# A change to a kernel

A Trainium2 kernel in Tile for eight cores. Each change is traced through the code before it is run; then its result is given, and at the end why.

## The inputs

From the reference program:

~~~python
kernel_name = 'mk_recurrent_d2_jaxref_r8_484435'
~~~

The reference program's inputs, by name, type and shape, before any split over the cores:

~~~text
L0_attn_x: bfloat16 [16, 256, 128]
L0_attn_W_qkv: bfloat16 [128, 384]
L0_attn_W_out: bfloat16 [128, 128]
L0_ffn_wg: bfloat16 [128, 8]
L0_ffn_W1: bfloat16 [8, 128, 512]
L0_ffn_b1: bfloat16 [8, 512]
L0_ffn_W2: bfloat16 [8, 512, 128]
L0_ffn_b2: bfloat16 [8, 128]
L1_attn_Wq: bfloat16 [128, 128]
L1_attn_Wk: bfloat16 [128, 128]
L1_attn_Wv: bfloat16 [128, 128]
L1_attn_Wo: bfloat16 [128, 128]
L1_attn_bo: bfloat16 [128]
L1_attn_denom_bias: bfloat16 [1, 16, 1, 1]
L1_ffn_cn_w1: bfloat16 [128, 128]
L1_ffn_cn_b1: bfloat16 [128]
L1_ffn_cn_w2: bfloat16 [128, 64]
L1_ffn_cn_b2: bfloat16 [64]
L1_ffn_cn_w3: bfloat16 [64, 32]
L1_ffn_cn_b3: bfloat16 [32]
L1_ffn_cn_w4: bfloat16 [32, 1]
L1_ffn_cn_b4: bfloat16 [1]
L1_ffn_gc_w1: bfloat16 [128, 64]
L1_ffn_gc_b1: bfloat16 [64]
L1_ffn_gc_w2: bfloat16 [64, 32]
L1_ffn_gc_b2: bfloat16 [32]
L1_ffn_gc_w3: bfloat16 [32, 1]
L1_ffn_gc_b3: bfloat16 [1]
L1_ffn_adaptive_range: bfloat16 [1]
~~~

## The kernel

This version passes the check below.

~~~python
import numpy as np
import ml_dtypes
from concourse import mybir
import concourse.bass as bass
BF = mybir.dt.bfloat16
F32 = mybir.dt.float32
FR = mybir.dt.float32r
A = mybir.AluOpType
ACT = mybir.ActivationFunctionType
X = mybir.AxisListType.X
NEG = -1e30
def input_shard_spec():
    return {"L0_attn_x": (("core_a", "core_b", "hbm"), None, None)}
def _tables():
    bf = ml_dtypes.bfloat16
    i = np.arange(128)
    m0 = np.where((i[None] <= i[:, None]) & (i[None] > i[:, None] - 32), 0.0, NEG)
    m1 = np.where(i[None] <= i[:, None], 0.0, NEG)
    def rows(m):
        return np.tile(m.reshape(4, 32, 128).transpose(1, 0, 2).reshape(32, 512), (4, 1))
    r = np.arange(32)
    atp = np.tile(np.where((i[None] >= 96) & (i[None] - 96 > r[:, None]), 0.0, NEG), (4, 1))
    i32 = np.tile(np.eye(32), (4, 1))
    rr, ch = i % 32, i // 32
    le, gt = r[:, None] <= rr[None], r[:, None] > rr[None]
    ma = np.where(ch % 2 == 0, le, gt)
    mb1 = np.where(ch % 2 == 1, le, gt)
    mb0 = mb1 & (ch != 0)
    ma, mb0, mb1 = [np.tile(np.where(m, 0.0, NEG), (4, 1)) for m in (ma, mb0, mb1)]
    eye = np.eye(128)
    ust = (i[:, None] < i[None]).astype(float)
    ones = np.ones((128, 128))
    lsel = np.zeros((128, 4, 128))
    for g in range(4):
        for j in range(4):
            lsel[32 * g + 8 * j, j] = 1
            lsel[32 * g + 8 * j + 1, j] = 1
    tm = np.zeros((128, 128))
    tm[:, 0:32] = eye[:, 64:96]
    tm[:, 32:64] = -eye[:, 96:128]
    tm[:, 64:96] = -eye[:, 0:32]
    tm[:, 96:128] = eye[:, 32:64]
    parts = dict(eye=eye, i32=i32, ma=ma, mb0=mb0, mb1=mb1, atp=atp, lsel=lsel.reshape(128, 512), at0=rows(m0),
                 ust=ust, ones=ones, tm=tm, as1=rows(m1.T), at1=rows(m1))
    off, o = {}, 0
    for k, v in parts.items():
        off[k] = (o, o + v.shape[1])
        o += v.shape[1]
    big = np.concatenate(list(parts.values()), 1).astype(bf)
    p = np.arange(128)
    jm = ((p[:, None] % 32) // 8 == np.arange(4)[None]).astype(np.float32)
    desc = np.tile((8.0 - np.arange(8))[None], (128, 1))
    small = np.concatenate([jm, jm * 8 ** -0.5, desc], 1).astype(np.float32)
    lt = (np.arange(8)[None] < np.arange(8)[:, None]).astype(np.float32)
    return big, off, small, lt
def kernel(tc, ins, outs):
    nc = tc.nc
    big, off, small, ltn = _tables()
    bigd = nc.inline_tensor(big)
    smalld = nc.inline_tensor(small)
    ltd = nc.inline_tensor(ltn)
    ET = mybir.EngineType
    pid = nc.sync.partition_id()
    with tc.tile_pool(name="c", bufs=1) as cp, tc.tile_pool(name="w", bufs=2) as wp, \
            tc.tile_pool(name="ps", bufs=1, space=bass.MemoryType.PSUM) as pp, \
            tc.manual_schedule(engines={ET.PE, ET.Activation, ET.DVE, ET.Pool, ET.SP}):
        nc.scalar.preload_act_table_set("natural_log_exp_and_others")
        x = cp.tile([128, 4, 128], BF, name="x")
        nc.sync.dma_start(x[:], ins["L0_attn_x"].rearrange("b t d -> (b t) d").rearrange("(n p) d -> p n d", p=128))
        wqkv = cp.tile([128, 384], BF, name="wqkv")
        nc.scalar.dma_start(wqkv[:], ins["L0_attn_W_qkv"][:, :])
        cb = cp.tile([128, big.shape[1]], BF, name="cb")
        NE = off["as1"][0]
        nc.sync.dma_start(cb[:, 0:NE], bigd[:, 0:NE])
        sm = cp.tile([128, 16], F32, name="sm")
        nc.scalar.dma_start(sm[:], smalld[:, :])
        wgb = cp.tile([128, 8], BF, name="wgb")
        nc.scalar.dma_start(wgb[:], ins["L0_ffn_wg"][:, :])
        C = {k: cb[:, a:b] for k, (a, b) in off.items()}
        jm = sm[:, 0:4]
        desc = sm[:, 8:16]
        wout = cp.tile([128, 128], BF, name="wout")
        nc.scalar.dma_start(wout[:], ins["L0_attn_W_out"][:, :])
        lt = cp.tile([128, 8], F32, name="lt")
        nc.sync.dma_start(lt[:], ltd[bass.ds(pid, 1), :].partition_broadcast(128))
        w1 = cp.tile([128, 8, 512], BF, name="w1")
        nc.sync.dma_start(w1[:], ins["L0_ffn_W1"].rearrange("e d f -> d e f"))
        b1r = cp.tile([8, 512], BF, name="b1r")
        nc.sync.dma_start(b1r[:], ins["L0_ffn_b1"][:, :])
        w2 = cp.tile([128, 8, 4, 128], BF, name="w2")
        nc.sync.dma_start(w2[:], ins["L0_ffn_W2"].rearrange("e (f c) d -> f e c d", c=4))
        b2r = cp.tile([1, 1024], BF, name="b2r")
        nc.sync.dma_start(b2r[:], ins["L0_ffn_b2"].rearrange("e d -> (e d)").unsqueeze(0))
        nc.sync.dma_start(cb[:, NE:], bigd[:, NE:])
        w4 = {}
        for n in ("Wk", "Wq", "Wv", "Wo"):
            w4[n] = cp.tile([128, 128], BF, name="l1" + n)
            nc.sync.dma_start(w4[n][:], ins["L1_attn_" + n][:, :])
        bo = cp.tile([1, 128], BF, name="bo")
        nc.sync.dma_start(bo[:], ins["L1_attn_bo"][:].unsqueeze(0))
        db = cp.tile([128, 16], BF, name="db")
        nc.sync.dma_start(db[:], ins["L1_attn_denom_bias"].rearrange("a h b c -> (a b c) h").partition_broadcast(128))
        cw = {}
        bcols = cp.tile([128, 16], BF, name="bcols")
        nc.gpsimd.memset(bcols[:], 0.0)
        bidx = {}
        for pre, dims in (("cn", [(128, 128), (128, 64), (64, 32), (32, 1)]), ("gc", [(128, 64), (64, 32), (32, 1)])):
            for li, (a, b) in enumerate(dims):
                nm = f"{pre}_w{li + 1}"
                t = cp.tile([a, b], BF, name=nm)
                nc.sync.dma_start(t[:], ins["L1_ffn_" + nm][:, :])
                cw[nm] = t
                bn = f"{pre}_b{li + 1}"
                ci = len(bidx)
                bidx[bn] = ci
                src = ins["L1_ffn_" + bn][:]
                if b == 1:
                    nc.sync.dma_start(bcols[:, ci:ci + 1], src.unsqueeze(0).partition_broadcast(128))
                else:
                    nc.sync.dma_start(bcols[0:b, ci:ci + 1], src.unsqueeze(1))
        nc.sync.dma_start(bcols[:, 7:8], ins["L1_ffn_adaptive_range"][:].unsqueeze(0).partition_broadcast(128))
        epsc = cp.tile([128, 1], F32, name="epsc")
        nc.gpsimd.memset(epsc[:], 1e-5)
        wqr = cp.tile([128, 256], FR, name="wqr")
        nc.gpsimd.tensor_copy(wqr[:], wqkv[:, 0:256])
        eyef = cp.tile([128, 128], F32, name="eyef")
        nc.gpsimd.tensor_copy(eyef[:], C["eye"])
        qE = cp.tile([128, 4, 192], FR, name="qE")
        qF = cp.tile([128, 2, 18, 32], FR, name="qF")
        nc.gpsimd.memset(qE[:, :, 64:128].bitcast(F32), 0.0)
        nc.gpsimd.memset(qF[:, :, 0:1, :].bitcast(F32), 0.0)
        for i in range(3):
            nc.gpsimd.memset(qF[:, :, 5 * i + 3:5 * i + 6, :].bitcast(F32), 0.0)
        nmz = []
        for i in range(4):
            z = cp.tile([128, 128], BF, name=f"nm_{i}")
            nc.gpsimd.memset(z[:], 0.0)
            nmz.append(z)
        va0 = cp.tile([128, 4, 16, 9], BF, name="va0")
        nc.gpsimd.memset(va0[:, :, :, 8:9], 1.0)
        va1 = cp.tile([128, 4, 16, 9], BF, name="va1")
        nc.gpsimd.memset(va1[:, :, :, 8:9], 1.0)
        wgf = cp.tile([128, 8], F32, name="wgf")
        nc.gpsimd.tensor_copy(wgf[:], wgb[:])
        ptp = []
        for i in range(2):
            z = cp.tile([128, 16, 128], BF, name=f"ptp{i}")
            nc.gpsimd.memset(z[:].rearrange("p a b -> p (a b)").bitcast(F32), 0.0)
            ptp.append(z)
        def PS(tag, dt=F32, shape=(128, 512), bufs=1):
            return pp.tile(list(shape), dt, name=tag, bufs=bufs)
        def MM():
            return PS("mm")
        def MMB():
            return pp.tile([128, 1024], BF, name="mm", bufs=1)
        mm = nc.tensor.matmul
        B32 = lambda ap: ap.unsqueeze(1).broadcast_to([32, 4, 32])
        i32 = C["i32"]
        def merge(*lanes):
            flat = []
            for lane in lanes:
                f = []
                for ops, fin in lane:
                    for i, o in enumerate(ops):
                        f.append((o, fin if i == len(ops) - 1 else None))
                flat.append(f)
            n = max(len(f) for f in flat)
            pos = [0] * len(flat)
            for i in range(n):
                for k, f in enumerate(flat):
                    while pos[k] < len(f) and pos[k] * n <= i * len(f):
                        o, fin = f[pos[k]]
                        pos[k] += 1
                        o()
                        if fin:
                            fin()
        def layernorm(src, dst, pfx, act):
            st = cp.tile([128, 4, 6], F32, name=pfx + "st")
            mv = cp.tile([128, 4, 2], F32, name=pfx + "mv")
            rs = cp.tile([128, 4], F32, name=pfx + "rs")
            for t in range(4):
                nc.vector.bn_stats(st[:, t, :], src[:, t, :])
            for t in range(4):
                nc.vector.bn_aggr(mv[:, t, :], st[:, t, :])
            nc.scalar.activation(rs[:], mv[:, :, 1], ACT.Ln, bias=epsc[:])
            nc.scalar.activation(rs[:], rs[:], ACT.Exp, scale=-0.5)
            for t in range(4):
                nc.vector.tensor_scalar(dst[:, t, :], src[:, t, :], mv[:, t, 0:1], rs[:, t:t + 1], A.subtract, A.mult)
        def st_task(L, t, kb, kind, g, km, q, nmT, pt, tag="ST", bufs=3):
            G = slice(32 * g, 32 * g + 32)
            tp = (32 * g, 0)
            nq = 32 if kind == "p" else 128
            h = {}
            def sv():
                if "s" not in h:
                    h["s"] = PS(tag, bufs=bufs)
                return h["s"][:, 0:4 * nq].rearrange("p (j k) -> p j k", j=4)
            def qj(j):
                mm(sv()[:, j, :], lhsT=km[G, j, kb * 128:kb * 128 + 128], rhs=q(G, t, nq), start=(j == 0), stop=False, tile_position=tp, skip_group_check=True)
            def mk(c):
                if kind == "p":
                    mm(sv(), lhsT=C["atp"][G, :], rhs=B32(i32[G, :]), start=False, stop=False, tile_position=tp, skip_group_check=True)
                else:
                    mm(sv()[:, :, 32 * c:32 * c + 32], lhsT=C[f"at{L}"][G, c * 128:(c + 1) * 128], rhs=B32(i32[G, :]), start=False, stop=False, tile_position=tp, skip_group_check=True)
            def nj(j):
                mm(sv()[:, j, :], lhsT=C["lsel"][G, j * 128:(j + 1) * 128], rhs=nmT[G, 0:nq], start=False, stop=(j == 3), tile_position=tp, skip_group_check=True)
            ops = [(lambda j=j: qj(j)) for j in range(4)]
            ops += [(lambda c=c: mk(c)) for c in range({"p": 1, "d": 4, "f": 0}[kind])]
            ops += [(lambda j=j: nj(j)) for j in range(4)]
            def fin():
                nc.scalar.activation(pt[:, 4 * g:4 * g + 4, 0:nq], sv(), ACT.Exp)
            return ops, fin
        def nm_T(nm):
            nt = MMB()
            nc.tensor.transpose(nt[:, 0:128], nm[:], C["eye"])
            nmT = wp.tile([128, 128], BF, name="nmT", bufs=4)
            nc.vector.tensor_copy(nmT[:], nt[:, 0:128])
            return nmT
        def pv_phase(t, pts, va, edb, oT):
            pv = PS("pv", shape=(128, 16, 9))
            for h in range(16):
                for bi, (pt, kb) in enumerate(pts):
                    mm(pv[:, h, :], lhsT=pt[:, h, :], rhs=va[:, kb, h, :], start=(bi == 0), stop=(bi == len(pts) - 1))
            rc = wp.tile([128, 16], F32, name="rc")
            if edb is not None:
                nc.vector.tensor_tensor(rc[:], pv[:, :, 8], edb[:], A.add)
                nc.vector.reciprocal(rc[:], rc[:])
            else:
                nc.vector.reciprocal(rc[:], pv[:, :, 8])
            o = wp.tile([128, 16, 8], BF, name="o")
            nc.vector.tensor_tensor(o[:], pv[:, :, 0:8], rc[:].unsqueeze(2).broadcast_to([128, 16, 8]), A.mult)
            def tail():
                ot = MMB()
                nc.tensor.transpose(ot[:, 0:128], o[:].rearrange("p h d -> p (h d)"), C["eye"])
                nc.scalar.activation(oT[:, t * 128:t * 128 + 128], ot[:, 0:128], ACT.Copy)
            return tail
        xn = cp.tile([128, 4, 128], F32, name="xn")
        layernorm(x, xn, "a", True)
        xf = cp.tile([128, 512], F32, name="xf")
        xr = cp.tile([128, 512], FR, name="xr")
        xb = cp.tile([128, 512], BF, name="xb")
        tps = PS("ST", bufs=3)
        for t in range(4):
            nc.tensor.transpose(tps[:, t * 128:(t + 1) * 128], xn[:, t, :], eyef[:])
        nc.vector.tensor_copy(xr[:], tps[:])
        nc.scalar.activation(xf[:], tps[:], ACT.Copy)
        nc.gpsimd.tensor_copy(xb[:], xf[:])
        km0 = cp.tile([128, 4, 512], FR, name="km0")
        kp = PS("ST", bufs=3)
        mm(kp[:], lhsT=wqr[:, 128:256], rhs=xr[:], start=True, stop=True)
        qp = PS("ST", bufs=3)
        mm(qp[:], lhsT=wqr[:, 0:128], rhs=xr[:], start=True, stop=True)
        SC = 8 ** -0.5
        for j in (0, 1):
            nc.vector.tensor_scalar(km0[:, j, :], kp[:], jm[:, j:j + 1], None, A.mult)
        for j in (2, 3):
            nc.scalar.activation(km0[:, j, :], kp[:], ACT.Copy, scale=jm[:, j:j + 1])
        nc.scalar.activation(qE[:].rearrange("p t (u k) -> p t u k", k=64)[:, :, 0:3:2, :], qp[:].rearrange("p (t u k) -> p t u k", u=2, k=64), ACT.Copy, scale=SC)
        qpb = qp[:].rearrange("p (b c k) -> p b c k", b=2, k=32)
        for i in range(3):
            nc.vector.tensor_scalar(qF[:, :, 5 * i + 1:5 * i + 3, :], qpb[:, :, 2 * i + 1:2 * i + 3, :], SC, None, A.mult)
        nc.vector.tensor_scalar(qF[:, :, 16:17, :], qpb[:, :, 7:8, :], SC, None, A.mult)
        mx0 = cp.tile([128, 4, 16], F32, name="mx0")
        def s0_task(b, g):
            G = slice(32 * g, 32 * g + 32)
            tp = (32 * g, 0)
            h = {}
            def out(tl, ab):
                if "s" not in h:
                    h["s"] = PS("S", bufs=3)
                return h["s"][:].rearrange("p (t j a k) -> p t j a k", t=2, j=4, a=2)[:, tl, :, ab, :]
            def op(tl, ab, lhsT, rhs, st, sp):
                mm(out(tl, ab), lhsT=lhsT, rhs=rhs, start=st, stop=sp, tile_position=tp, skip_group_check=True)
            ops = []
            for tl in range(2):
                t = 2 * b + tl
                K = lambda c: km0[G, :, b * 256 + c * 32:b * 256 + c * 32 + 32]
                F = lambda p0: qF[G, b, p0:p0 + 4, :]
                c0 = 4 * tl
                seq = [(0, qE[G, t, 0:128], K(c0)), (0, qE[G, t, 64:192], K(c0 + 2)), (0, C["ma"][G, :], B32(i32[G, :])),
                       (1, F(10 * tl), K(c0 + 1)), (1, F(10 * tl + 3), K(c0 + 3))]
                if tl:
                    seq.append((1, F(7), K(3)))
                seq.append((1, C[f"mb{tl}"][G, :], B32(i32[G, :])))
                for ab in range(2):
                    ss = [z for z in seq if z[0] == ab]
                    for i, z in enumerate(ss):
                        ops.append(lambda tl=tl, z=z, st=(i == 0), sp=(i == len(ss) - 1): op(tl, z[0], z[1], z[2], st, sp))
            def fin():
                nc.vector.tensor_reduce(mx0[:, 2 * b:2 * b + 2, 4 * g:4 * g + 4], h["s"][:].rearrange("p (t j k) -> p t j k", t=2, j=4), X, A.max)
            return ops, fin
        def nm0(t):
            nc.vector.tensor_scalar(nmz[t][:].rearrange("p (h e) -> p h e", e=8)[:, :, 0], mx0[:, t, :], -1.0, None, A.mult)
            return nm_T(nmz[t])
        q0 = lambda G, t, nq: qE[G, t, 0:32] if nq == 32 else qE[G, t, :].rearrange("p (u k) -> p u k", k=64)[:, 0:3:2, :]
        oT0 = cp.tile([128, 512], BF, name="oT0")
        merge([s0_task(0, 0), s0_task(0, 2)], [s0_task(0, 1), s0_task(0, 3)])
        vp = PS("ST", bufs=3)
        for t in range(4):
            mm(vp[:, t * 128:(t + 1) * 128], lhsT=xb[:, t * 128:(t + 1) * 128], rhs=wqkv[:, 256:384], start=True, stop=True)
        nc.scalar.activation(va0[:, :, :, 0:8], vp[:].rearrange("p (t h d) -> p t h d", t=4, h=16), ACT.Copy)
        lg = PS("pv", shape=(128, 4, 8))
        for t in range(4):
            mm(lg[:, t, :], lhsT=xf[:, t * 128:(t + 1) * 128], rhs=wgf[:], start=True, stop=True)
        nmT = {0: nm0(0), 1: nm0(1)}
        lgs = cp.tile([128, 4, 8], F32, name="lgs")
        nc.vector.tensor_copy(lgs[:], lg[:])
        pt = {t: wp.tile([128, 16, 128], BF, name="pt", bufs=4) for t in (0,)}
        ST = lambda t, g: st_task(0, t, t, "d", g, km0, q0, nmT[t], pt[t])
        STp = lambda t, g: st_task(0, t, t - 1, "p", g, km0, q0, nmT[t], ptp[t // 2])
        merge([s0_task(1, g) for g in range(4)], [ST(0, g) for g in (2, 3, 0, 1)])
        lmx = cp.tile([128, 4], F32, name="lmx")
        nc.vector.tensor_reduce(lmx[:], lgs[:], X, A.max)
        lb = lmx[:].unsqueeze(2).broadcast_to([128, 4, 8])
        nc.vector.tensor_tensor(lgs[:], lgs[:], lb, A.subtract)
        oh = cp.tile([128, 4, 8], F32, name="oh")
        db8 = desc.unsqueeze(1).broadcast_to([128, 4, 8])
        nc.vector.scalar_tensor_tensor(oh[:], lgs[:], 0.0, db8, A.is_ge, A.mult)
        nc.vector.tensor_reduce(lmx[:], oh[:], X, A.max)
        nc.vector.tensor_tensor(oh[:], lb, db8, A.is_equal)
        ohb = cp.tile([128, 4, 8], BF, name="ohb")
        nc.vector.tensor_copy(ohb[:], oh[:])
        pt[1] = wp.tile([128, 16, 128], BF, name="pt", bufs=4)
        merge([ST(1, 0), ST(1, 2)], [ST(1, 1), ST(1, 3)])
        le = cp.tile([128, 4, 8], F32, name="le")
        nc.scalar.activation(le[:], lgs[:], ACT.Exp)
        tail = pv_phase(0, [(pt[0], 0)], va0, None, oT0)
        merge([STp(1, 0), STp(1, 2)], [STp(1, 1), STp(1, 3)])
        rkp = MM()[:, 0:40].rearrange("p (t e) -> p t e", e=8)
        for t in range(5):
            for u in range(t):
                mm(rkp[:, t, :], lhsT=C["ones"], rhs=ohb[:, u, :], start=(u == 0), stop=(t == 4 and u == 3))
            if t < 4:
                mm(rkp[:, t, :], lhsT=C["ust"], rhs=ohb[:, t, :], start=(t == 0), stop=True)
        rk = cp.tile([128, 5, 8], F32, name="rk")
        nc.vector.tensor_copy(rk[:], rkp)
        every = cp.tile([128, 8, 8], F32, name="every")
        with tc.collective(replica_groups=[list(range(8))], shared_outs=[every[:]], sems=1) as cc:
            (recv,) = cc.sems
            cc.remote_dma_broadcast_einops(every[:], rk[:, 4, :], remote_sem=recv, repeat="R p f -> S p R f")
            cc.wait_inc(recv, 16, acquire=[every[:]])
        nmT[2] = nm0(2)
        nmT[3] = nm0(3)
        tail()
        pt[2] = wp.tile([128, 16, 128], BF, name="pt", bufs=4)
        merge([ST(2, 0), ST(2, 2)], [ST(2, 1), ST(2, 3)])
        tail = pv_phase(1, [(pt[1], 1), (ptp[0], 0)], va0, None, oT0)
        pt[3] = wp.tile([128, 16, 128], BF, name="pt", bufs=4)
        merge([ST(3, 0), ST(3, 2)], [ST(3, 1), ST(3, 3)])
        tail()
        tail = pv_phase(2, [(pt[2], 2)], va0, None, oT0)
        merge([STp(3, 0), STp(3, 2)], [STp(3, 1), STp(3, 3)])
        tail()
        tail = pv_phase(3, [(pt[3], 3), (ptp[1], 2)], va0, None, oT0)
        comb = cp.tile([128, 4], F32, name="comb")
        nc.vector.tensor_reduce(comb[:], le[:], X, A.add)
        nc.vector.reciprocal(comb[:], comb[:])
        base = cp.tile([128, 8], F32, name="base")
        ev2 = cp.tile([128, 8, 8], F32, name="ev2")
        nc.vector.tensor_tensor(ev2[:], every[:], lt[:].unsqueeze(2).broadcast_to([128, 8, 8]), A.mult)
        nc.vector.tensor_reduce(base[:], ev2[:].rearrange("p r e -> p e r"), X, A.add)
        vm = cp.tile([128, 4, 8], F32, name="vm")
        nc.vector.tensor_tensor(vm[:], rk[:, 0:4, :], base[:].unsqueeze(1).broadcast_to([128, 4, 8]), A.add)
        nc.vector.scalar_tensor_tensor(vm[:], vm[:], 640.5, oh[:], A.is_lt, A.mult)
        nc.vector.tensor_tensor(vm[:], vm[:], comb[:].unsqueeze(2).broadcast_to([128, 4, 8]), A.mult)
        b1p = MMB()
        for c in range(4):
            nc.tensor.transpose(b1p[:, 8 * c:8 * c + 8], b1r[:, c:512:4], C["eye"][0:8, 0:8])
        b1c = cp.tile([128, 4, 8], F32, name="b1c")
        nc.vector.tensor_copy(b1c[:], b1p[:, 0:32].rearrange("p (c e) -> p c e", e=8))
        acc = cp.tile([128, 4, 128], F32, name="acc")
        nc.gpsimd.memset(acc[:], 0.0)
        def moe_h(e):
            hts = []
            for c in range(4):
                hp = PS("ST", bufs=3)
                mm(hp[:], lhsT=w1[:, e, c:512:4], rhs=xb[:], start=True, stop=True)
                h = wp.tile([128, 512], BF, name=f"h{c}", bufs=2)
                nc.scalar.activation(h[:], hp[:], ACT.Gelu, bias=b1c[:, c, e:e + 1])
                hts.append(h)
            return hts
        def moe_y(e, hts):
            yp = PS("S", bufs=3)
            for t in range(4):
                ys = yp[:, t * 128:(t + 1) * 128]
                for c in range(4):
                    mm(ys, lhsT=hts[c][:, t * 128:(t + 1) * 128], rhs=w2[:, e, c, :], start=(c == 0), stop=False)
                mm(ys, lhsT=C["ones"][0:1, :], rhs=b2r[0:1, e * 128:(e + 1) * 128], start=False, stop=True)
                nc.vector.scalar_tensor_tensor(acc[:, t, :], ys, vm[:, t, e:e + 1], acc[:, t, :], A.mult, A.add)
        s0 = cp.tile([128, 4, 128], F32, name="s0")
        bc = cp.tile([128, 16], F32, name="bc")
        wT = {}
        prev = moe_h(0)
        tail()
        sp = MM()
        for t in range(4):
            mm(sp[:, t * 128:(t + 1) * 128], lhsT=oT0[:, t * 128:(t + 1) * 128], rhs=wout[:], start=True, stop=True)
        nc.vector.tensor_scalar(s0[:].rearrange("p a b -> p (a b)"), sp[:], 0.5, None, A.mult)
        for e in range(1, 9):
            nxt = moe_h(e) if e < 8 else None
            moe_y(e - 1, prev)
            prev = nxt
            if e == 3:
                for n in ("Wq", "Wk", "Wv", "Wo"):
                    wtp = MMB()
                    nc.tensor.transpose(wtp[:, 0:128], w4[n][:], C["eye"])
                    wT[n] = cp.tile([128, 128], FR if n in ("Wq", "Wk") else BF, name="T" + n)
                    nc.vector.tensor_copy(wT[n][:], wtp[:, 0:128])
            if e == 5:
                nc.vector.tensor_copy(bc[:], bcols[:])
                for dst, srcn, f in ((8, bidx["cn_b4"], .5), (9, bidx["gc_b3"], .5), (10, 7, .3), (11, 7, .7)):
                    nc.vector.tensor_scalar(bc[:, dst:dst + 1], bc[:, srcn:srcn + 1], f, None, A.mult)
        th = cp.tile([128, 4, 128], F32, name="th")
        nc.scalar.activation(th[:], acc[:], ACT.Tanh, scale=0.5)
        nc.vector.scalar_tensor_tensor(th[:], th[:], 1.0, acc[:], A.add, A.mult)
        nc.vector.tensor_tensor(th[:], th[:], s0[:], A.mult)
        x1 = cp.tile([128, 4, 128], F32, name="x1")
        nc.vector.tensor_tensor(x1[:], th[:], x[:], A.add)
        nc.scalar.preload_act_table_set("natural_log_exp_and_others")
        edb = cp.tile([128, 16], F32, name="edb")
        nc.scalar.activation(edb[:], db[:], ACT.Exp)
        xn1 = cp.tile([128, 4, 128], F32, name="xn1")
        layernorm(x1, xn1, "b", True)
        xr1 = cp.tile([128, 512], FR, name="xr1")
        xb1 = cp.tile([128, 512], BF, name="xb1")
        tps = PS("ST", bufs=3)
        for t in range(4):
            nc.tensor.transpose(tps[:, t * 128:(t + 1) * 128], xn1[:, t, :], eyef[:])
        nc.vector.tensor_copy(xr1[:], tps[:])
        nc.scalar.activation(xb1[:], tps[:], ACT.Copy)
        km1 = cp.tile([128, 4, 512], FR, name="km1")
        qT1 = cp.tile([128, 512], FR, name="qT1")
        kp = PS("ST", bufs=3)
        mm(kp[:], lhsT=wT["Wk"][:], rhs=xr1[:], start=True, stop=True)
        qp = PS("ST", bufs=3)
        mm(qp[:], lhsT=wT["Wq"][:], rhs=xr1[:], start=True, stop=True)
        for j in (0, 1):
            nc.vector.tensor_scalar(km1[:, j, :], kp[:], jm[:, j:j + 1], None, A.mult)
        for j in (2, 3):
            nc.scalar.activation(km1[:, j, :], kp[:], ACT.Copy, scale=jm[:, j:j + 1])
        nc.vector.tensor_scalar(qT1[:], qp[:], SC, None, A.mult)
        q1 = lambda G, t, nq: qT1[G, t * 128:t * 128 + nq]
        mx1 = cp.tile([128, 4, 2, 16], F32, name="mx1")
        oT1 = cp.tile([128, 512], BF, name="oT1")
        def s1_tasks(t):
            kbs = [(t, "d")] + ([(t - 1, "f")] if t % 2 else [])
            r = []
            for bi, (kb, kind) in enumerate(kbs):
                for g in range(4):
                    def mk(bi=bi, kb=kb, kind=kind, g=g):
                        G = slice(32 * g, 32 * g + 32)
                        tp = (32 * g, 0)
                        h = {}
                        def first():
                            h["s"] = PS("S", bufs=3)
                            mm(h["s"][:].rearrange("p (j k) -> p j k", j=4), lhsT=qT1[G, t * 128:(t + 1) * 128], rhs=km1[G, :, kb * 128:(kb + 1) * 128],
                               start=True, stop=(kind == "f"), tile_position=tp, skip_group_check=True)
                        def msk(c):
                            mm(h["s"][:].rearrange("p (j k) -> p j k", j=4)[:, :, 32 * c:32 * c + 32], lhsT=C["as1"][G, c * 128:(c + 1) * 128],
                               rhs=B32(i32[G, :]), start=False, stop=(c == 3), tile_position=tp, skip_group_check=True)
                        def fin():
                            nc.vector.tensor_reduce(mx1[:, t, bi, 4 * g:4 * g + 4], h["s"][:].rearrange("p (j k) -> p j k", j=4), X, A.max)
                        return [first] + ([(lambda c=c: msk(c)) for c in range(4)] if kind == "d" else []), fin
                    r.append(mk())
            return r
        def nm1(t):
            if t % 2:
                nc.vector.tensor_tensor(mx1[:, t, 0, :], mx1[:, t, 0, :], mx1[:, t, 1, :], A.max)
            hv = nmz[t][:].rearrange("p (h e) -> p h e", e=8)
            nc.vector.tensor_scalar(hv[:, :, 0], mx1[:, t, 0, :], -1.0, None, A.mult)
            nc.vector.scalar_tensor_tensor(hv[:, :, 1], mx1[:, t, 0, :], -1.0, hv[:, :, 0], A.mult, A.subtract)
            return nm_T(nmz[t])
        def st1_tasks(t, gs=(2, 3, 0, 1)):
            kbs = [(t, "d")] + ([(t - 1, "f")] if t % 2 else [])
            pts = [(wp.tile([128, 16, 128], BF, name="pt", bufs=4), kb) for kb, _ in kbs]
            return [st_task(1, t, kb, kind, g, km1, q1, nmT1[t], pts[bi][0]) for bi, (kb, kind) in enumerate(kbs) for g in gs], pts
        order = (0, 1, 3, 2)
        nmT1 = {}
        s = s1_tasks(0)
        merge(s[0::2], s[1::2])
        vp = PS("ST", bufs=3)
        for t in range(4):
            mm(vp[:, t * 128:(t + 1) * 128], lhsT=xb1[:, t * 128:(t + 1) * 128], rhs=wT["Wv"][:], start=True, stop=True)
        nc.scalar.activation(va1[:, :, :, 0:8], vp[:].rearrange("p (t h d) -> p t h d", t=4, h=16), ACT.Copy)
        tail = None
        pending = None
        for i, t in enumerate(order):
            nmT1[t] = nm1(t)
            sts, pts = st1_tasks(t)
            lanes = [sts]
            if i < 3:
                lanes.append(s1_tasks(order[i + 1]))
                merge(*lanes)
            else:
                merge(sts[0::2], sts[1::2])
            if pending:
                pending()
            tl = pv_phase(t, pts, va1, edb, oT1)
            pending = tl
        pending()
        s1 = cp.tile([128, 4, 128], F32, name="s1")
        sp = MM()
        for t in range(4):
            mm(sp[:, t * 128:(t + 1) * 128], lhsT=oT1[:, t * 128:(t + 1) * 128], rhs=wT["Wo"][:], start=True, stop=False)
            mm(sp[:, t * 128:(t + 1) * 128], lhsT=C["ones"][0:1, :], rhs=bo[:], start=False, stop=True)
        nc.scalar.activation(s1[:].rearrange("p a b -> p (a b)"), sp[:], ACT.Copy, scale=0.5)
        nc.scalar.preload_act_table_set("gelu_and_others")
        ctx = cp.tile([128, 2], F32, name="ctx")
        ctxb = cp.tile([128, 2], BF, name="ctxb")
        nc.vector.tensor_reduce(ctx[:], xr1[:].bitcast(F32).rearrange("p (b t) -> p b t", b=2), X, A.add)
        nc.vector.tensor_scalar(ctxb[:], ctx[:], 1.0 / 256, None, A.mult)
        g3b = cp.tile([32, 128], BF, name="g3b")
        nc.vector.tensor_copy(g3b[:], cw["gc_w3"][:].broadcast_to([32, 128]))
        c4b = cp.tile([32, 128], BF, name="c4b")
        nc.vector.tensor_copy(c4b[:], cw["cn_w4"][:].broadcast_to([32, 128]))
        cbb = cp.tile([128, 2], F32, name="cbb")
        def stage(w, cur, b, bias, width, func=ACT.Gelu, scale=1.0, dt=BF):
            p = PS("ST", bufs=3)
            mm(p[0:b, 0:width], lhsT=w, rhs=cur, start=True, stop=True)
            h = wp.tile([b, width], dt, name=f"fh{b}_{width}_{func == ACT.Tanh}", bufs=4)
            nc.scalar.activation(h[:], p[0:b, 0:width], func, bias=bc[0:b, bias:bias + 1], scale=scale)
            return h[:]
        h = stage(cw["gc_w1"][:], ctxb[:], 64, bidx["gc_b1"], 2)
        h = stage(cw["gc_w2"][:], h, 32, bidx["gc_b2"], 2)
        h = stage(g3b[:], h, 128, 9, 2, ACT.Tanh, 0.5, F32)
        nc.vector.tensor_scalar(cbb[:], h, bc[:, 11:12], 0.1, A.mult, A.add)
        tw = cp.tile([128, 512], BF, name="tw")
        tt0 = PS("S", bufs=3)
        mm(tt0[:], lhsT=C["tm"], rhs=xb1[:], start=True, stop=True)
        nc.vector.tensor_copy(tw[:], tt0[:])
        o = [xb1[:, 0:256], xb1[:, 256:512]]
        tv = [tw[:, 0:256], tw[:, 256:512]]
        W = 256
        for cyc in range(3):
            hh = list(o)
            for li, b in enumerate((128, 64, 32)):
                for k in range(2):
                    hh[k] = stage(cw[f"cn_w{li + 1}"][:], hh[k], b, bidx[f"cn_b{li + 1}"], W)
            for k in range(2):
                r = stage(c4b[:], hh[k], 128, 8, W, ACT.Tanh, 0.5)
                c = wp.tile([128, W], BF, name="cpl")
                nc.vector.tensor_scalar(c[:], r, bc[:, 10:11], cbb[:, k:k + 1], A.mult, A.add)
                ct = wp.tile([128, W], BF, name="ct")
                nc.vector.tensor_tensor(ct[:], c[:], tv[k], A.mult)
                on = wp.tile([128, W], BF, name="on", bufs=4)
                nc.vector.tensor_tensor(on[:], ct[:], o[k], A.add)
                if cyc < 2:
                    co = wp.tile([128, W], BF, name="co")
                    nc.vector.tensor_tensor(co[:], c[:], o[k], A.mult)
                    tn = wp.tile([128, W], BF, name="tn", bufs=4)
                    nc.vector.tensor_tensor(tn[:], tv[k], co[:], A.subtract)
                    tv[k] = tn[:]
                o[k] = on[:]
        mine = cp.tile([128, 4, 128], BF, name="mine")
        for k in range(2):
            sg = wp.tile([128, W], BF, name="sg")
            nc.scalar.activation(sg[:], o[k], ACT.Tanh, scale=0.5)
            gt = wp.tile([128, W], BF, name="gt")
            nc.vector.scalar_tensor_tensor(gt[:], sg[:], 1.0, o[k], A.add, A.mult)
            gp = pp.tile([128, 1024], BF, name="S", bufs=3)
            for t in range(2):
                nc.tensor.transpose(gp[:, t * 128:(t + 1) * 128], gt[:, t * 128:(t + 1) * 128], C["eye"])
            sg1 = wp.tile([128, 2, 128], F32, name="sg1")
            nc.vector.tensor_tensor(sg1[:], gp[:, 0:256].rearrange("p (a b) -> p a b", a=2), s1[:, 2 * k:2 * k + 2, :], A.mult)
            nc.vector.tensor_tensor(mine[:, 2 * k:2 * k + 2, :], sg1[:], x1[:, 2 * k:2 * k + 2, :], A.add)
        allo = cp.tile([128, 8, 512], BF, name="allo")
        with tc.collective(replica_groups=[list(range(8))], shared_outs=[allo[:]], sems=1) as cc:
            (recv,) = cc.sems
            cc.remote_dma_broadcast_einops(allo[:], mine[:].rearrange("p a b -> p (a b)"), remote_sem=recv, repeat="R p f -> S p R f")
            cc.wait_inc(recv, 16, acquire=[allo[:]])
        nc.sync.dma_start(outs[0].rearrange("b t d -> (b t) d").rearrange("(n p) d -> p n d", p=128),
                          allo[:].rearrange("p r (a b) -> p (r a) b", a=4))
~~~

## The check

Each version is built for the chip and then run in the instruction-level simulator with its race detector on. The run must end, and the outputs must be finite and agree with the reference within bounds. A version can fail by a data race, a semaphore race, a deadlock, NaN or inf, wrong values, a read of memory that it has not written, or a refusal by the build. The simulator fills memory that was never written with NaN and refuses most reads of bytes that still belong to an earlier tile. Tile gives a tile its slot at its first write; tiles of one tag take their slots in the order in which the code first writes them, while other ready work may be reordered; a deadlock over slots is found when the kernel is built.

## Change 1, to the kernel above

~~~diff
--- before.py
+++ after.py
@@ -147,6 +147,13 @@
             z = cp.tile([128, 16, 128], BF, name=f"ptp{i}")
             nc.gpsimd.memset(z[:].rearrange("p a b -> p (a b)").bitcast(F32), 0.0)
             ptp.append(z)
+        wz = cp.tile([128, 512], BF, name="wz")
+        nc.vector.memset(wz[:], 0.0)
+        pvb = pp.tile([128, 512], F32, name="pvb", bufs=1)
+        def fill(n):
+            for _ in range(n):
+                nc.tensor.matmul(pvb[:, 144:512], lhsT=wz[:, 0:128], rhs=wz[:, 128:496], start=True, stop=True, skip_group_check=True)
+        fill(14)
         def PS(tag, dt=F32, shape=(128, 512), bufs=1):
             return pp.tile(list(shape), dt, name=tag, bufs=bufs)
         def MM():
@@ -196,7 +203,7 @@
                     h["s"] = PS(tag, bufs=bufs)
                 return h["s"][:, 0:4 * nq].rearrange("p (j k) -> p j k", j=4)
             def qj(j):
-                mm(sv()[:, j, :], lhsT=km[G, j, kb * 128:kb * 128 + 128], rhs=q(G, t, nq), start=(j == 0), stop=False, tile_position=tp, skip_group_check=True)
+                mm(sv(), lhsT=km[G, kb * 128:kb * 128 + 128], rhs=q[t][G, :, 0:nq], start=True, stop=False, tile_position=tp, skip_group_check=True)
             def mk(c):
                 if kind == "p":
                     mm(sv(), lhsT=C["atp"][G, :], rhs=B32(i32[G, :]), start=False, stop=False, tile_position=tp, skip_group_check=True)
@@ -204,7 +211,7 @@
                     mm(sv()[:, :, 32 * c:32 * c + 32], lhsT=C[f"at{L}"][G, c * 128:(c + 1) * 128], rhs=B32(i32[G, :]), start=False, stop=False, tile_position=tp, skip_group_check=True)
             def nj(j):
                 mm(sv()[:, j, :], lhsT=C["lsel"][G, j * 128:(j + 1) * 128], rhs=nmT[G, 0:nq], start=False, stop=(j == 3), tile_position=tp, skip_group_check=True)
-            ops = [(lambda j=j: qj(j)) for j in range(4)]
+            ops = [lambda: qj(0)]
             ops += [(lambda c=c: mk(c)) for c in range({"p": 1, "d": 4, "f": 0}[kind])]
             ops += [(lambda j=j: nj(j)) for j in range(4)]
             def fin():
@@ -217,7 +224,7 @@
             nc.vector.tensor_copy(nmT[:], nt[:, 0:128])
             return nmT
         def pv_phase(t, pts, va, edb, oT):
-            pv = PS("pv", shape=(128, 16, 9))
+            pv = pvb[:, 0:144].rearrange("p (h d) -> p h d", d=9)
             for h in range(16):
                 for bi, (pt, kb) in enumerate(pts):
                     mm(pv[:, h, :], lhsT=pt[:, h, :], rhs=va[:, kb, h, :], start=(bi == 0), stop=(bi == len(pts) - 1))
@@ -246,6 +253,7 @@
         nc.scalar.activation(xf[:], tps[:], ACT.Copy)
         nc.gpsimd.tensor_copy(xb[:], xf[:])
         km0 = cp.tile([128, 4, 512], FR, name="km0")
+        fill(7)
         kp = PS("ST", bufs=3)
         mm(kp[:], lhsT=wqr[:, 128:256], rhs=xr[:], start=True, stop=True)
         qp = PS("ST", bufs=3)
@@ -257,9 +265,18 @@
             nc.scalar.activation(km0[:, j, :], kp[:], ACT.Copy, scale=jm[:, j:j + 1])
         nc.scalar.activation(qE[:].rearrange("p t (u k) -> p t u k", k=64)[:, :, 0:3:2, :], qp[:].rearrange("p (t u k) -> p t u k", u=2, k=64), ACT.Copy, scale=SC)
         qpb = qp[:].rearrange("p (b c k) -> p b c k", b=2, k=32)
+        kT0 = cp.tile([128, 512], FR, name="kT0")
+        nc.scalar.activation(kT0[:], kp[:], ACT.Copy)
+        q0 = []
+        for t in range(4):
+            qm = cp.tile([128, 4, 128], FR, name=f"qm0_{t}")
+            q0.append(qm)
+            qv = qE[:, t, :].rearrange("p (u k) -> p u k", k=64)[:, 0:3:2, :].unsqueeze(1).broadcast_to([128, 4, 2, 64])
+            nc.gpsimd.tensor_tensor(qm[:].rearrange("p j (u k) -> p j u k", k=64), qv, jm.unsqueeze(2).unsqueeze(3).broadcast_to([128, 4, 2, 64]), A.mult)
         for i in range(3):
             nc.vector.tensor_scalar(qF[:, :, 5 * i + 1:5 * i + 3, :], qpb[:, :, 2 * i + 1:2 * i + 3, :], SC, None, A.mult)
         nc.vector.tensor_scalar(qF[:, :, 16:17, :], qpb[:, :, 7:8, :], SC, None, A.mult)
+        fill(13)
         mx0 = cp.tile([128, 4, 16], F32, name="mx0")
         def s0_task(b, g):
             G = slice(32 * g, 32 * g + 32)
@@ -292,22 +309,22 @@
         def nm0(t):
             nc.vector.tensor_scalar(nmz[t][:].rearrange("p (h e) -> p h e", e=8)[:, :, 0], mx0[:, t, :], -1.0, None, A.mult)
             return nm_T(nmz[t])
-        q0 = lambda G, t, nq: qE[G, t, 0:32] if nq == 32 else qE[G, t, :].rearrange("p (u k) -> p u k", k=64)[:, 0:3:2, :]
         oT0 = cp.tile([128, 512], BF, name="oT0")
         merge([s0_task(0, 0), s0_task(0, 2)], [s0_task(0, 1), s0_task(0, 3)])
         vp = PS("ST", bufs=3)
         for t in range(4):
             mm(vp[:, t * 128:(t + 1) * 128], lhsT=xb[:, t * 128:(t + 1) * 128], rhs=wqkv[:, 256:384], start=True, stop=True)
         nc.scalar.activation(va0[:, :, :, 0:8], vp[:].rearrange("p (t h d) -> p t h d", t=4, h=16), ACT.Copy)
-        lg = PS("pv", shape=(128, 4, 8))
+        lg = MM()[:, 0:32].rearrange("p (t e) -> p t e", e=8)
         for t in range(4):
             mm(lg[:, t, :], lhsT=xf[:, t * 128:(t + 1) * 128], rhs=wgf[:], start=True, stop=True)
-        nmT = {0: nm0(0), 1: nm0(1)}
         lgs = cp.tile([128, 4, 8], F32, name="lgs")
         nc.vector.tensor_copy(lgs[:], lg[:])
+        fill(8)
+        nmT = {0: nm0(0), 1: nm0(1)}
         pt = {t: wp.tile([128, 16, 128], BF, name="pt", bufs=4) for t in (0,)}
-        ST = lambda t, g: st_task(0, t, t, "d", g, km0, q0, nmT[t], pt[t])
-        STp = lambda t, g: st_task(0, t, t - 1, "p", g, km0, q0, nmT[t], ptp[t // 2])
+        ST = lambda t, g: st_task(0, t, t, "d", g, kT0, q0, nmT[t], pt[t])
+        STp = lambda t, g: st_task(0, t, t - 1, "p", g, kT0, q0, nmT[t], ptp[t // 2])
         merge([s0_task(1, g) for g in range(4)], [ST(0, g) for g in (2, 3, 0, 1)])
         lmx = cp.tile([128, 4], F32, name="lmx")
         nc.vector.tensor_reduce(lmx[:], lgs[:], X, A.max)
@@ -439,7 +456,14 @@
         for j in (2, 3):
             nc.scalar.activation(km1[:, j, :], kp[:], ACT.Copy, scale=jm[:, j:j + 1])
         nc.vector.tensor_scalar(qT1[:], qp[:], SC, None, A.mult)
-        q1 = lambda G, t, nq: qT1[G, t * 128:t * 128 + nq]
+        kT1 = cp.tile([128, 512], FR, name="kT1")
+        nc.scalar.activation(kT1[:], kp[:], ACT.Copy)
+        q1 = []
+        for t in range(4):
+            qm = cp.tile([128, 4, 128], FR, name=f"qm1_{t}")
+            q1.append(qm)
+        for t in (0, 1, 3, 2):
+            nc.gpsimd.tensor_tensor(q1[t][:], qT1[:, t * 128:(t + 1) * 128].unsqueeze(1).broadcast_to([128, 4, 128]), jm.unsqueeze(2).broadcast_to([128, 4, 128]), A.mult)
         mx1 = cp.tile([128, 4, 2, 16], F32, name="mx1")
         oT1 = cp.tile([128, 512], BF, name="oT1")
         def s1_tasks(t):
@@ -473,7 +497,7 @@
         def st1_tasks(t, gs=(2, 3, 0, 1)):
             kbs = [(t, "d")] + ([(t - 1, "f")] if t % 2 else [])
             pts = [(wp.tile([128, 16, 128], BF, name="pt", bufs=4), kb) for kb, _ in kbs]
-            return [st_task(1, t, kb, kind, g, km1, q1, nmT1[t], pts[bi][0]) for bi, (kb, kind) in enumerate(kbs) for g in gs], pts
+            return [st_task(1, t, kb, kind, g, kT1, q1, nmT1[t], pts[bi][0]) for bi, (kb, kind) in enumerate(kbs) for g in gs], pts
         order = (0, 1, 3, 2)
         nmT1 = {}
         s = s1_tasks(0)
~~~

### Trace

1. Hunks in order.
 (a) Adds `wz` (SBUF bf16, 1 KiB per partition), `pvb` (one PSUM bank), `fill(n)` and `fill(14)`.
 (b) `qj` becomes one matmul over all four j, taking 2-D `km` and a list `q[t]`; the ops list shrinks to `qj(0)`.
 (c) `pv` becomes columns 0:144 of `pvb`.
 (d) Adds `fill(7)`.
 (e) Adds `kT0` (ACT), four `qm0_t` (Pool) and `fill(13)`.
 (f) Removes the `q0` lambda, moves `lg` from tag pv to tag mm, adds `fill(8)`, moves `nm0(0)` and `nm0(1)` after the `lgs` copy, and repoints `ST`/`STp` to `kT0`.
 (g) Adds `kT1` and four `qm1_t`.
 (h) `st1_tasks` uses `kT1`.

2. PSUM banks. Before: mm 1, ST 3, S 3, pv 1, which makes 8. After: mm 1, ST 3, S 3, pvb 1. Does any `PS("pv")` remain? Its two users were `pv_phase` and `lg`; both were rewritten, so no ninth bank is requested. `gp` shares tag S as before.

3. Fill operands. The output `pvb[:, 144:512]` has 368 fp32 columns and stays inside one bank. `rhs=wz[:, 128:496]` has 368 columns, and lhsT is 128x128 bf16. `nc.vector.memset(wz[:], 0.0)` covers all 512 columns and precedes `fill(14)`, so no unwritten byte is read. The output is finite and nobody reads columns 144:512.

4. Can a fill destroy a partial sum? The Trainium skill's PSUM page says that a `first_mm` matmul clears the written bits of the whole 2 KiB bank, not merely its own columns. A fill between the two matmuls of an accumulating head, such as `pts=[(pt[1],1),(ptp[0],0)]`, would therefore lose a partial. The fills stand at four sites: setup, before `kp`, before `mx0`, and before `nm0(0)`. The first `pv_phase(0, ...)` comes later. All five engines are under `manual_schedule`, and matmuls complete in program order, so all 42 fills precede head 0. Within `pv_phase`, head h closes before head h+1 starts.

5. Reuse of `pvb` across phases. Previously a new tile gave the wait through slot release; now one tile is rewritten. In phase 0, DVE reads `pv[:, :, 8]` and `pv[:, :, 0:8]`. Phase 1 head 0 then writes columns 0:9. These are accesses to one tensor and one bank by two engines; Tile tracks write-after-read and serializes same-bank pairs. The last phase of layer 1 behaves likewise. No engine reads `pvb` during any fill. The tails read `o`, an SBUF tile, so deferring them holds nothing in `pvb`.

6. The mm slot (bufs=1). `lg = MM()[:, 0:32]` is shaped 4x8; four fp32 matmuls write 8 columns each, all 32. `nc.vector.tensor_copy(lgs[:], lg[:])` is its last reader and now stands before `nm0(0)`. With the old order, PE's transpose into mm would have waited for a DVE copy queued behind DVE's own wait for that transpose. Here the DVE order is lgs copy, nmz write, nmT copy, and the PE order is lg, fill, transpose. No cycle appears. `nm0(1)` takes mm after the first nmT copy. Later, `rkp` is copied to `rk` before `nm0(2)`, unchanged.

7. New score arithmetic. Old: row p of K masked by `jm[p,j]`, times q. New: unmasked K times q masked by `jm[p,j]`. The mask is 0 or 1 on the same contraction row, so every product is the same. Is the scale applied once? `qE` carries `SC`, and the mask is `sm[:, 0:4]`, not the scaled columns 4:8. Layer 1 takes `qT1`, already scaled. The scale is single in both.

8. Shapes by kind. "d": `sv()` is [128,4,128], lhsT `km[G, kb*128:...]` is [32,128], rhs `q[t][G,:,0:128]` is [32,4,128], 512 columns. "p": nq=32, output 128 contiguous columns, rhs [32,4,32] at step 128. "f", t=1: kb=0, rhs `q1[1]`. `start=True` covers every column that `mk` and `nj` later add to, and `stop=(j == 3)` still closes. Old j=0 start with later overwriting j has the same result.

9. Is `qm0_t` the right query order? `qE[:, t, :]` is 192 columns viewed as 3x64, and `0:3:2` gives columns 0:64 and 128:192, exactly where the ACT copy puts q. The result lands at j*128 + u*64 + k. The first 32 match the old `qE[G, t, 0:32]`. The ACT write precedes the Pool read in trace order, so a dependency exists.

10. Pool legality. All operands are in SBUF: `qE`/`qT1`, `sm`, `qm`. Nothing touches PSUM. Each pattern has three free dimensions at most ([4,2,64]), and the skill lists tensor_tensor as three 3-D patterns. Inputs are float32r and float32, with output float32r, as the matmul operand needs; both are 4-byte. A refusal for the mixed pair is not shown by any printed line. Every core reads its own partitions, so the stale-read warning between Q7 cores is not engaged. With DVE's two-input operations only port blocking arises, which costs time.

11. `kT0` and `kT1`. ACT reads `kp` in full and writes all 512 columns as FR. `kp` holds one of three ST slots, with `qp` another. The next ST users come afterwards and wait for release; ACT's copy takes its data from kp's matmul. DVE and ACT reads of the kp bank are serialized by bank tracking. `kT1` is traced before `st1_tasks` reads it.

12. Pool queue order. `qm0` operations follow the `xb` copy and wait for `qE`; Pool work behind them (among it the `acc` memset and `qm1`) does not feed `qE`. `qm1` tiles are issued 0,1,3,2, and all four have their own tags. No backward wait arises.

13. Lanes in `merge`. A "d" task now has 1+4+4=9 ops and an `s0_task` has 13. Each lane finishes one task before starting the next, so at most two ST or S tiles are being filled at once, against bufs=3; a filled tile still holds its slot until its Exp or reduce has read it. The pt order is unchanged: first writes remain in `fin`, and `pv_phase` comes after them.

14. Space. Growth is 1+2+8+2+8 = 21 KiB per partition. The large existing items (w1 8, w2 8, km0/km1 16, ptp 8, pt 16, allo 8, cb 6, h tiles 8, and the rest) sum to roughly 150 KiB, giving about 170 against 208. The margin is wide.

15. Row tiles in one bank. Each ST task uses a single `tp`; a later task with another row group gets the slot only after the Exp has read it. `pvb` sees full-array matmuls only. No two row tiles write one bank together.

16. Weighing. No fault was found. The riskiest access is the bank that fills and `pv` share, closed by all fills standing before `tail = pv_phase(0, ...)` on an in-order PE. Next is slot mm, closed by the `lgs` copy preceding `nm0(0)`. The remaining doubt is builder acceptance of the Pool multiply with float32r. The forecast is a pass.

Verdict before the run: it passes the check (chance of passing: 87 in 100).

### Result

The version passed the check.

## Why change 1 passed

A near version deadlocked:

~~~text
concourse.bass_interp.DeadlockException: Deadlock detected!
Tile mm_373 (needed by I-374, InstMatmult from kernel.py::222) is waiting for a slot of tag 'mm' (without tag= or offset=, a tile's tag is its name) of pool 'ps' (bufs=1); all of that tag's slots are held by mm_359.
If the tiles on a line above must be live at the same time, raise bufs= for their tag or give some of them another tag.
Core 0, ins I-376, InstTensorCopy from kernel.py::224 deadlocked waiting for instruction I-374, InstMatmult from kernel.py::222 to complete in instruction I-376
[cut]
~~~

From that version to this one:

~~~diff
--- before.py
+++ after.py
@@ -319,8 +319,8 @@
         for t in range(4):
             mm(lg[:, t, :], lhsT=xf[:, t * 128:(t + 1) * 128], rhs=wgf[:], start=True, stop=True)
+        lgs = cp.tile([128, 4, 8], F32, name="lgs")
+        nc.vector.tensor_copy(lgs[:], lg[:])
         fill(8)
         nmT = {0: nm0(0), 1: nm0(1)}
-        lgs = cp.tile([128, 4, 8], F32, name="lgs")
-        nc.vector.tensor_copy(lgs[:], lg[:])
         pt = {t: wp.tile([128, 16, 128], BF, name="pt", bufs=4) for t in (0,)}
         ST = lambda t, g: st_task(0, t, t, "d", g, kT0, q0, nmT[t], pt[t])
~~~

The place most easily broken is tag `mm`, which has `bufs=1`. The change moves `lg` from tag `pv` into `MM()`, so `lg` and the transpose tile inside `nm_T` now need the same slot. The slot is free only after the last reader of `lg`, `nc.vector.tensor_copy(lgs[:], lg[:])`. Here that copy precedes `nmT = {0: nm0(0), 1: nm0(1)}`. VectorE therefore runs the `lgs` copy first, the slot is released, the transpose writes, and the `nmT` copy follows.

The near version has the same lines with the `lgs` copy after `nm0`. Its message says mm_373 waits for the only `mm` slot, held by mm_359, and that I-376, a tensor copy, waits for the matmult I-374. By the hunk headers, line 222 is the transpose in `nm_T` and line 224 the copy into `nmT`, so mm_373 is `nt` and I-376 is the `nmT` copy. mm_359 is `lg`: the four `lg` matmuls, the eight fills and the `nmz` write account for the 13 numbers from 360 to 372. Under `tc.manual_schedule` VectorE keeps the written order, so the `lgs` copy stands behind I-376. I-376 needs I-374, I-374 needs the slot, and the slot needs the `lgs` copy. The deciding rule, one slot held until its last reader, comes from the message and the code. In the kernel before the change, `lg` had tag `pv`, which kept the late copy harmless.

`pvb` is safe too: all 42 fills are traced before the first `pv_phase`, and TensorE completes matmuls in program order.

On a chip. No chip run of this version is shown, and a pass in the simulator leaves that open.

The trace in hindsight. The forecast was right, and for the real cause. Step 6 decided it: it names the slot, the last reader of `lg`, and the cycle that the opposite order would form, which is the cycle in the near version's message. Step 4's 42 fills recount as 14+7+13+8. Step 13's 9 and 13 ops, step 3's 368 columns and step 14's 21 KiB of growth also recount. The result settles step 10's open doubt: the builder accepts the Pool multiply of float32r by float32. Step 14's total of existing tiles was an estimate, but the margin is wide.

To carry over. When a tile is moved into a `bufs=1` tag that other tiles share under a manual schedule, check that its last reader is issued before any instruction on the same engine that waits for the tag's next tile.
